# A change to a kernel

A Trainium2 kernel in raw Bass. Each change is traced through the code before it is run; then its result is given, and at the end why.

## The reference

~~~python
import numpy as np
import jax
import jax.numpy as jnp
def _softmax(x, axis=-1):
    return jax.nn.softmax(x, axis=axis)
def _gelu(x):
    return jax.nn.gelu(x, approximate=True)
def _silu(x):
    return jax.nn.silu(x)
def _sigmoid(x):
    return jax.nn.sigmoid(x)
def _layernorm(x, axis=-1, eps=1e-05):
    m = jnp.mean(x, axis=axis, keepdims=True)
    v = jnp.var(x, axis=axis, keepdims=True)
    return (x - m) / jnp.sqrt(v + eps)
def _scatter_add(tgt, idx, src, axis=0):
    return tgt.at[idx].add(src)
def _segment_sum(src, seg, n):
    return jax.ops.segment_sum(src, seg, n)
kernel_name = 'mk_prb_d1_jaxref_r8_9ae71d'
def setup_inputs(seed: int=0):
    np.random.seed(seed)
    _w = jnp.asarray
    def _L0_attn_setup():
        import jax, jax.numpy as jnp
        import numpy as np
        IN_DIM = 128
        OUT_DIM = 128
        key = jax.random.key(seed)
        ks = jax.random.split(key, 7)
        B, S = (4, 256)
        x = jax.random.normal(ks[0], (B, S, IN_DIM), dtype=jnp.float32)
        s = 1.0 / np.sqrt(IN_DIM)
        Wk = jax.random.uniform(ks[1], (OUT_DIM, IN_DIM), minval=-s, maxval=s, dtype=jnp.float32)
        Wq = jax.random.uniform(ks[2], (OUT_DIM, IN_DIM), minval=-s, maxval=s, dtype=jnp.float32)
        Wv = jax.random.uniform(ks[3], (OUT_DIM, IN_DIM), minval=-s, maxval=s, dtype=jnp.float32)
        bk = jax.random.uniform(ks[4], (OUT_DIM,), minval=-s, maxval=s, dtype=jnp.float32)
        bq = jax.random.uniform(ks[5], (OUT_DIM,), minval=-s, maxval=s, dtype=jnp.float32)
        bv = jax.random.uniform(ks[6], (OUT_DIM,), minval=-s, maxval=s, dtype=jnp.float32)
        return {'x': x, 'Wk': Wk, 'bk': bk, 'Wq': Wq, 'bq': bq, 'Wv': Wv, 'bv': bv}
    _L0_attn_in = _L0_attn_setup()
    def _L0_ffn_setup():
        import jax, jax.numpy as jnp
        import numpy as np
        D_MODEL = 128
        D_HIDDEN = 512
        NUM_BANKS = 16
        NUM_SELECTED = 2
        key = jax.random.key(seed)
        ks = jax.random.split(key, 7)
        s = 0.02
        return {'tensor': jax.random.normal(ks[0], (4, 128, D_MODEL), dtype=jnp.float32), 'Wr': jax.random.normal(ks[1], (D_MODEL, NUM_BANKS), dtype=jnp.float32) * s, 'br': jnp.zeros((NUM_BANKS,), dtype=jnp.float32), 'W1': jax.random.normal(ks[2], (NUM_BANKS, D_MODEL, D_HIDDEN), dtype=jnp.float32) * s, 'b1': jnp.zeros((NUM_BANKS, D_HIDDEN), dtype=jnp.float32), 'W2': jax.random.normal(ks[3], (NUM_BANKS, D_HIDDEN, D_MODEL), dtype=jnp.float32) * s, 'b2': jnp.zeros((NUM_BANKS, D_MODEL), dtype=jnp.float32)}
    _L0_ffn_in = _L0_ffn_setup()
    _d = {'L0_attn_x': _L0_attn_in['x'], 'L0_attn_Wk': _L0_attn_in['Wk'], 'L0_attn_bk': _L0_attn_in['bk'], 'L0_attn_Wq': _L0_attn_in['Wq'], 'L0_attn_bq': _L0_attn_in['bq'], 'L0_attn_Wv': _L0_attn_in['Wv'], 'L0_attn_bv': _L0_attn_in['bv'], 'L0_ffn_Wr': _L0_ffn_in['Wr'], 'L0_ffn_br': _L0_ffn_in['br'], 'L0_ffn_W1': _L0_ffn_in['W1'], 'L0_ffn_b1': _L0_ffn_in['b1'], 'L0_ffn_W2': _L0_ffn_in['W2'], 'L0_ffn_b2': _L0_ffn_in['b2']}
    _x0 = _d['L0_attn_x']
    _d['L0_attn_x'] = jax.random.normal(jax.random.fold_in(jax.random.key(seed), 1), (2, 1024, 128), dtype=_x0.dtype)
    del _x0
    return _d
def reference(L0_attn_x, L0_attn_Wk, L0_attn_bk, L0_attn_Wq, L0_attn_bq, L0_attn_Wv, L0_attn_bv, L0_ffn_Wr, L0_ffn_br, L0_ffn_W1, L0_ffn_b1, L0_ffn_W2, L0_ffn_b2):
    def _L0_attn_ref(x, Wk, bk, Wq, bq, Wv, bv):
        import jax, jax.numpy as jnp
        import numpy as np
        IN_DIM = 128
        OUT_DIM = 128
        k = jnp.einsum('bsi,oi->bso', x, Wk) + bk
        q = jnp.einsum('bsi,oi->bso', x, Wq) + bq
        v = jnp.einsum('bsi,oi->bso', x, Wv) + bv
        d = k.shape[-1]
        scores = jnp.einsum('bqd,bkd->bqk', q, k) * d ** (-0.5)
        S = x.shape[1]
        causal = jnp.tril(jnp.ones((S, S), dtype=bool))
        scores = jnp.where(causal, scores, -jnp.inf)
        attn = jax.nn.softmax(scores, axis=-1)
        return jnp.einsum('bqk,bkd->bqd', attn, v)
    def _L0_ffn_ref(tensor, Wr, br, W1, b1, W2, b2):
        import jax, jax.numpy as jnp
        import numpy as np
        D_MODEL = 128
        D_HIDDEN = 512
        NUM_BANKS = 16
        NUM_SELECTED = 2
        logits = jnp.einsum('bsd,de->bse', tensor, Wr) + br
        probs = jax.nn.softmax(logits, axis=-1)
        topv, topi = jax.lax.top_k(probs, NUM_SELECTED)
        gate = jnp.sum(jax.nn.one_hot(topi, NUM_BANKS, dtype=tensor.dtype) * topv[..., None], axis=-2)
        h = jax.nn.relu(jnp.einsum('bsd,edh->bseh', tensor, W1) + b1)
        y = jnp.einsum('bseh,ehm->bsem', h, W2) + b2
        out = jnp.einsum('bse,bsem->bsm', gate, y)
        return out
    x = L0_attn_x
    xn = _layernorm(x, axis=-1)
    x = x + _L0_attn_ref(xn, L0_attn_Wk, L0_attn_bk, L0_attn_Wq, L0_attn_bq, L0_attn_Wv, L0_attn_bv) + _L0_ffn_ref(xn, L0_ffn_Wr, L0_ffn_br, L0_ffn_W1, L0_ffn_b1, L0_ffn_W2, L0_ffn_b2)
    return x
_drawn_inputs = setup_inputs
def setup_inputs(seed=0):
    import zlib
    import numpy as np
    out = dict(_drawn_inputs(seed))
    spreads = {'L0_ffn_br': (0.0, 0.617), 'L0_ffn_b1': (0.0, 0.8), 'L0_ffn_b2': (0.0, 0.621)}
    factors = {'L0_attn_bk': 64.0,
     'L0_attn_bq': 30.672,
     'L0_ffn_Wr': 3.811,
     'L0_ffn_W1': 7.095,
     'L0_ffn_W2': 5.466,
     'L0_attn_Wq': 3.09}
    for name, (base, spread) in spreads.items():
        noise = np.random.default_rng([zlib.crc32(name.encode()), seed]).standard_normal(out[name].shape)
        drawn = base * np.exp(spread * noise) if base else spread * noise
        out[name] = jnp.asarray(drawn.astype(out[name].dtype))
    for name, factor in factors.items():
        out[name] = (out[name] * factor).astype(out[name].dtype)
    return out
~~~

## The kernel

This version passes the check below. Parts that the changes do not touch are left out, as marked.

~~~python
from contextlib import ExitStack
import concourse.bass as bass
from concourse import mybir
ALU = mybir.AluOpType
ACT = mybir.ActivationFunctionType
AX = mybir.AxisListType
F32 = mybir.dt.float32
F16 = mybir.dt.float16
I32 = mybir.dt.int32
P = 128
HUGE = 3.0e38
def attention_and_top2_experts(nc, x, Wk, bk, Wq, bq, Wv, bv, Wr, br, W1, b1, W2, b2, out):
    B, S, D = x.shape
    E = Wr.shape[1]
    HID = W1.shape[2]
    K = 2
    NT = B * S // P
    TB = S // P
    NCH = HID // P
    TILES = K * NT + E - 1
    EPS = 1e-5
    SCALE = float(D) ** -0.5
    G = 4
    NG = NT // G
    assert D == P and HID == NCH * P
    ROW = 2 * D + 4
# ... lines 27 to 31 left out
    RAW = 6
    WG = 2
    NST, NHB, NYB = 6, 3, 4
    XG = 12
# ... lines 36 to 42 stand in the diff
            return ctx.enter_context(nc.sbuf_tensor(name, shape, dt))
        def sem(name):
            return ctx.enter_context(nc.semaphore(name))
        xin = sb("xin", [P, NT, D], F32)
        xn = sb("xn", [P, NT, D], F32)
        xT = sb("xT", [P, NT * P], F32)
        qT = sb("qT", [P, NT * P], F32)
        kT = sb("kT", [P, NT * P], F32)
# ... lines 51 to 57 stand in the diff
        bvb = sb("bvb", [P, D], F32)
        b1rows = sb("b1rows", [P, HID], F32)
        b1parts = sb("b1parts", [P, HID], F16)
# ... lines 61 to 66 left out
        ident16 = sb("ident16", [P, P], F16)
        causal = sb("causal", [P, P], F32)
        before = sb("before", [P, P], F16)
        ones16 = sb("ones16", [P, P], F16)
# ... lines 71 to 83 stand in the diff
        slotrow = sb("slotrow", [P, K, NT], I32)
        cnt = sb("cnt", [P, E], I32)
        ntile = sb("ntile", [P, E], I32)
# ... lines 87 to 105 left out
        slot_space = sb("slot_space", [P, TILES * ROW], F16)
        slots = slot_space[:, :].rearrange("p (t c) -> p t c", t=TILES)
        rows = slot_space[:, 0:K * NT * ROW].rearrange("p (k t c) -> p k t c", k=K, t=NT)
# ... lines 109 to 111 left out
        ybuf = space[:, stage_w:stage_w + ybuf_w].bitcast(F32).rearrange("p (s d) -> p s d", s=NYB)
# ... lines 113 to 121 left out
        wqkvT = early(3 * D).rearrange("p (n d) -> p n d", n=3)
# ... lines 123 to 125 left out
        lg, lg2, hit, ex, incl, pos = (per_expert() for _ in range(6))
        oh = early(K * E * NT).rearrange("p (k e t) -> p k e t", k=K, e=E)
# ... lines 128 to 136 stand in the diff
            "p (k t c) -> p k t c", k=K, t=NT)
        wts_f = wts[:, :, :].rearrange("p e c -> p (e c)").bitcast(F32).rearrange("p (e c) -> p e c", e=E)
        stage_f = space[:, 0:stage_w].bitcast(F32).rearrange(
            "p (s c) -> p s c", s=NST)
        wts_i = wts[:, :, :].rearrange("p e c -> p (e c)").bitcast(I32).rearrange("p (e c) -> p e c", e=E)
        stage_i = space[:, 0:stage_w].bitcast(I32).rearrange("p (s c) -> p s c", s=NST)
        pS = [ctx.enter_context(nc.psum_tensor(f"pS{n}", [P, 1024], F32)) for n in range(2)]
        pT = [ctx.enter_context(nc.psum_tensor(f"pT{n}", [P, 512], F32)) for n in range(2)]
        pO = [ctx.enter_context(nc.psum_tensor(f"pO{n}", [P, 512], F32)) for n in range(2)]
# ... lines 146 to 154 left out
        blank_sent = sem("blank_sent")
        rows_sent = sem("rows_sent")
        slots_in = [sem(f"slots_in{n}") for n in range(NXG)]
        staged = [sem(f"staged{n}") for n in range(NST)]
        y_sent = [sem(f"y_sent{n}") for n in range(NYB)]
# ... lines 160 to 180 left out
        gap_done = sem("gap_done")
        ex_done = sem("ex_done")
# ... lines 183 to 199 left out
        pt_act = sem("pt_act")
        pt_dve = sem("pt_dve")
        o_done = sem("o_done")
        o_read = sem("o_read")
        xs_done = sem("xs_done")
        xs_copied = sem("xs_copied")
        l1_done = sem("l1_done")
        hi_done = sem("hi_done")
# ... lines 208 to 213 stand in the diff
        slots_v = slots_dram.rearrange("(p t) c -> p t c", p=P)
        pairs_v = pairs_dram.rearrange("(t p k) d -> p t k d", p=P, k=K)
# ... lines 216 to 219 left out
        def low_part(e):
            return wts[:, e, 0:4 * HID].rearrange("p (w a h) -> p w a h", w=2, a=2)[:, :, 1, :]
# ... lines 222 to 229 stand in the diff
        HIGH_LATE = {1: (14,), 3: (15,)}
        LOW_LATE = {1: (10,), 3: (11,), 5: (12,), 7: (13,), 9: (14,), 11: (15,)}
        def sums_bank(g):
            return pO[[t for t in SCALES if g in SCALES[t]][0] % 2]
        @block.sync
        def _(sp):
            def load_x(g):
                sp.dma_start(xin[:, G * g:G * g + G, :], x_v[:, G * g:G * g + G, :]).then_inc(x_in[g], 16)
            load_x(0)
            load_x(1)
            sp.dma_start(wr[:, :], Wr).then_inc(router_in, 16)
            load_x(2)
            sp.dma_start(brb[:, :], br.rearrange("(a e) -> a e", a=1).broadcast_to([P, E])).then_inc(router_in, 16)
            load_x(3)
            for n, w in enumerate((Wq, Wk, Wv)):
                sp.dma_start(wqkv[:, n, :], w).then_inc(proj_in, 16)
            sp.dma_start(bqk[:, 0:1], bq.rearrange("(p a) -> p a", a=1)).then_inc(proj_in, 16)
            sp.dma_start(bqk[:, 1:2], bk.rearrange("(p a) -> p a", a=1)).then_inc(proj_in, 16)
            def load_weights(n):
                if 2 * n >= RAW:
                    sp.wait_ge(wlo_done, 2 * n - RAW + 2)
                r = 2 * n % RAW
                sp.dma_start(raw[:, r:r + 2, 0, :], w1_v[:, 2 * n:2 * n + 2, :]).then_inc(w_in[n], 16)
                sp.dma_start(raw[:, r:r + 2, 1, :], w2_v[:, 2 * n:2 * n + 2, :]).then_inc(w_in[n], 16)
            load_weights(0)
            sp.dma_start(b1cols[:, :, :], b1.rearrange("e (p c) -> p e c", p=P)).then_inc(b1cols_in, 16)
            load_weights(1)
            load_weights(2)
            sp.dma_start(bvb[:, :], bv.rearrange("(a d) -> a d", a=1).broadcast_to([P, D])).then_inc(bias_in, 16)
# ... lines 259 to 273 stand in the diff
                e = nc.s_assert_within(
                    sp.value_load(expert[0:1, j:j + 1]), 0, min(j, E - 1),
                    skip_runtime_bounds_check_because="every expert has a tile")
                if j < E:
                    sp.wait_ge(wlo_done, j + 1)
                if j >= NST:
                    sp.wait_ge(y_done, j - NST + 1)
                sp.dma_start(stage_i[:, j % NST, :],
                             wts_i[:, bass.ds(e, 1), KIT_AT // 2:EW // 2].rearrange("p a c -> p (a c)")).then_inc(staged[j % NST], 16)
            for n in range(NYB):
                sp.wait_ge(y_sent[n], 16 * len(range(n, TILES, NYB)))
            for n in range(NYL):
                sp.dma_start(pairs[:, TYL * n:TYL * n + TYL, :, :],
                             pairs_v[:, TYL * n:TYL * n + TYL, :, :]).then_inc(pairs_in[n], 16)
            for n in range(NYL):
                sp.wait_ge(res_done, n + 1)
                sp.dma_start(out_v[:, TYL * n:TYL * n + TYL, :], xin[:, TYL * n:TYL * n + TYL, :]).then_inc(out_sent, 16)
            sp.wait_ge(out_sent, 16 * NYL)
        @block.gpsimd
        def _(pool):
            made = [0]
            def step(ins):
                made[0] += 1
                ins.then_inc(pool_step, 1)
                pool.wait_ge(pool_step, made[0])
            pool.memset(epsc[:, :], EPS)
            step(pool.memset(ident[:, :], 0.0))
# ... lines 301 to 308 stand in the diff
                pool.memset(rev[:, e, :], float(E - e))
            pool.memset(keep[:, :, 1:NT], 1.0)
            pool.memset(keep[:, :, 0:1], 0.0)
            pool.memset(ones16[:, :], 1.0)
            step(pool.memset(ones[:, :], 1.0))
# ... lines 314 to 320 stand in the diff
            pool.affine_select(out=causal[:, :], in_=causal[:, :], compare_op=ALU.is_ge, fill=-HUGE,
                               base=0, pattern=[[-1, P]], channel_multiplier=1)
# ... lines 323 to 325 left out
            pool.tensor_tensor(diag[:, :], diag[:, :], ident[:, 32:32 + E], ALU.add).then_inc(consts, 1)
            sel = wts[:, :, KIT_AT + SEL:KIT_AT + SEL + P]
            step(pool.memset(sel, 0.0))
            for half in range(2):
                step(pool.affine_select(out=sel, in_=sel, compare_op=ALU.not_equal, fill=1.0,
                                        base=-32 * half, pattern=[[-1, E], [0, P]], channel_multiplier=1))
            def high(n):
                e = POOL_HIGH[n]
                pool.wait_ge(scale_done, e // WG + 1)
                pool.tensor_tensor(high_part(e), raw[:, e % RAW, :, :],
                                   wscale[:, e:e + 1, None].broadcast_to([P, 2, HID]), ALU.mult).then_inc(whi_pool, 1)
            pool.wait_ge(bias_in, 16 * 3)
            for g in range(NG):
                pool.wait_ge(xn_done, g + 1)
                here = slice(G * g, G * g + G)
                pool.tensor_tensor(xin[:, here, :], xin[:, here, :], bvb[:, None, :].broadcast_to([P, G, D]),
                                   ALU.add).then_inc(xbv_done, 1)
            for n in range(2):
                high(n)
            pool.wait_ge(blank_sent, 16)
            pool.wait_ge(rows_done, NG)
            pool.wait_ge(slotrow_done, 1)
# ... lines 348 to 360 stand in the diff
        @block.scalar
        def _(act):
            act.wait_ge(ident_made, 1)
            def std_of(g):
                act.wait_ge(var_done, g + 1)
                nc.scalar.activation(std[:, G * g:G * g + G], mv[:, G * g:G * g + G, 1], ACT.Sqrt,
                                     bias=epsc[:, :]).then_inc(std_done, 1)
            def xT_copy(g):
                act.wait_ge(xT_done, g + 1)
                nc.scalar.copy(xT[:, G * P * g:G * P * (g + 1)], pT[g % 2][:, :]).then_inc(xT_copied, 1)
            def rows_hi(g):
                act.wait_ge(xn_done, g + 1)
                nc.scalar.copy(rows[:, 0, G * g:G * g + G, 0:D], xn[:, G * g:G * g + G, :]).then_inc(hi_rows, 1)
# ... lines 374 to 380 left out
            def squares(e):
                act.wait_ge(w_in[e // 2], 32)
                nc.scalar.activation(low_part(e), raw[:, e % RAW, :, :], ACT.Square, scale=16.0,
                                     accum_out=sumsq[:, e:e + 1]).then_inc(sq_done, 1)
# ... lines 385 to 387 left out
            nc.scalar.copy(wqkvT[:, :, :], pO[1][:, 0:3 * D].rearrange("p (n d) -> p n d", n=3)).then_inc(wT_copied, 1)
            act.wait_ge(proj_in, 16 * 5)
            for g in range(NG):
                for n, to in enumerate((qT, kT)):
                    act.wait_ge(proj_done, 3 * g + n + 1)
                    nc.scalar.activation(to[:, G * P * g:G * P * (g + 1)], pA(3 * g + n), ACT.Identity,
                                         bias=bqk[:, n:n + 1]).then_inc(proj_copied, 1)
                act.wait_ge(proj_done, 3 * g + 3)
                nc.scalar.copy(v[:, G * g:G * g + G, :],
                               pA(3 * g + 2).rearrange("p (t d) -> p t d", t=G)).then_inc(proj_copied, 1)
# ... lines 398 to 406 stand in the diff
                                     scale=wscale[:, e:e + 1]).then_inc(whi_act, 1)
            def softmax(t):
                n = (t % TB + 1) * P
                act.wait_ge(max_done, t + 1)
                if t >= 2:
                    act.wait_ge(pt_done, groups_until(t - 1))
                nc.scalar.activation(probs[:, t % 2, 0:n], pS[t % 2][:, 0:n], ACT.Exp, bias=negm[:, t:t + 1],
                                     scale=SCALE, accum_out=rsum[:, t:t + 1]).then_inc(exp_done, 1)
            def probsT_copy(t):
# ... lines 416 to 434 stand in the diff
            def xs_copy(j):
                act.wait_ge(xs_done, j + 1)
# ... lines 437 to 442 stand in the diff
                act.wait_ge(l1_done, j + 1)
                if j >= NHB:
                    act.wait_ge(l2_done, j - NHB + 1)
                nc.scalar.activation(hid[:, j % NHB, 0, :], pA(j), ACT.Relu).then_inc(hi_done, 1)
                for e in HIGH_LATE.get(j, ()):
# ... lines 448 to 453 stand in the diff
            def step(ins):
                made[0] += 1
                ins.then_inc(dve_step, 1)
                dve.wait_ge(dve_step, made[0])
            def moments(g):
                dve.wait_ge(x_in[g], 16)
                for t in range(G * g, G * g + G):
                    ins = dve.bn_stats(stats[:, t, :], xin[:, t, :])
                step(ins)
                for t in range(G * g, G * g + G):
                    ins = dve.bn_aggr(mv[:, t, :], stats[:, t, :])
                ins.then_inc(var_done, 1)
            def normalise(g):
                dve.wait_ge(std_done, g + 1)
                step(dve.reciprocal(rstd[:, G * g:G * g + G], std[:, G * g:G * g + G]))
                for t in range(G * g, G * g + G):
                    ins = dve.tensor_scalar(xn[:, t, :], xin[:, t, :], mv[:, t, 0:1], rstd[:, t:t + 1],
                                            ALU.subtract, ALU.mult)
                ins.then_inc(xn_done, 1)
            def rows_lo(g):
# ... lines 474 to 476 left out
                dve.tensor_copy(rows[:, 1, G * g:G * g + G, 0:2 * D],
                                rows[:, 0, G * g:G * g + G, 0:2 * D]).then_inc(rows_done, 1)
# ... lines 479 to 483 left out
            def scales(g):
                s = slice(WG * g, WG * g + WG)
                dve.wait_ge(sums_done, g + 1)
                step(dve.tensor_scalar(expo[:, s], sums_bank(g)[:, s].bitcast(I32), 1, None, ALU.logical_shift_right))
                step(dve.tensor_scalar(expo2[:, s], expo[:, s], float(127 << 22), None, ALU.add))
                step(dve.tensor_scalar(pw[:, s], expo2[:, s], 0xFF << 23, None, ALU.bitwise_and))
                dve.tensor_scalar(wscale[:, s].bitcast(I32), pw[:, s], -1.0, float((254 + 13) << 23), ALU.mult,
                                  ALU.add).then_inc(scale_done, 1)
                dve.scalar_tensor_tensor(out=wts_f[:, s, KIT_AT // 2 + CF], in0=pw[:, s].bitcast(F32),
                                         scalar=2.0 ** -26, in1=pw[:, s].bitcast(F32),
                                         op0=ALU.mult, op1=ALU.mult)
# ... lines 495 to 510 left out
            def by_token(a):
                return a.rearrange("p e t -> p t e")
# ... lines 513 to 515 left out
            for k, logits in enumerate((lg, lg2)):
# ... lines 517 to 520 left out
                if k == 0:
                    step(dve.scalar_tensor_tensor(out=lg2[:, :, :], in0=oh[:, 0, :, :], scalar=-HUGE,
                                                  in1=lg[:, :, :], op0=ALU.mult, op1=ALU.add))
                    step(dve.tensor_reduce(best[:, 1, :], by_token(lg2[:, :, :]), AX.X, ALU.max))
            dve.tensor_tensor(chosen[:, :, :], oh[:, 0, :, :], oh[:, 1, :, :], ALU.add).then_inc(chosen_done, 1)
# ... lines 526 to 531 stand in the diff
            def flat(a):
                return a.rearrange("p e t -> p (e t)")
            step(dve.tensor_tensor_scan(flat(incl[:, :, :]), flat(keep[:, :, :]), total, 0.0, ALU.mult, ALU.add))
            step(dve.tensor_tensor(flat(pos[:, :, :]), flat(incl[:, :, :]), total, ALU.subtract))
            step(dve.tensor_tensor(flat(pos[:, :, :]), flat(pos[:, :, :]), rank, ALU.add))
            step(dve.tensor_scalar(cnt[:, :], incl[:, :, NT - 1], 1.0, float(P - 1), ALU.max, ALU.add))
# ... lines 538 to 549 left out
            dve.scalar_tensor_tensor(out=slotrow[:, :, :], in0=posi[:, :, :], scalar=float(TILES),
                                     in1=posr[:, :, :], op0=ALU.mult, op1=ALU.add).then_inc(slotrow_done, 1)
            step(dve.tensor_tensor(past[:, :, :], cum[0:1, None, :].broadcast_to([1, TILES + 1, E]),
                                   tileno[0:1, :, None].broadcast_to([1, TILES + 1, E]), ALU.is_le))
            step(dve.tensor_reduce(expertf[:, :], past[:, :, :], AX.X, ALU.add))
# ... lines 555 to 564 stand in the diff
                else:
                    dve.wait_ge(whi_act, sum(a not in POOL_HIGH for a in range(e + 1)))
                dve.wait_ge(scale_done, e // WG + 1)
                dve.scalar_tensor_tensor(out=low_part(e), in0=raw[:, e % RAW, :, :], scalar=wscale[:, e:e + 1],
                                         in1=high_part(e), op0=ALU.mult, op1=ALU.subtract).then_inc(wlo_done, 1)
            def row_max(t):
                i = t % TB
                sc = pS[t % 2]
                dve.wait_ge(s_done, t + 1)
                if i:
                    step(dve.tensor_reduce(m0[:, t:t + 1], sc[:, 0:i * P], AX.X, ALU.max))
                step(dve.tensor_tensor_reduce(out=sc[:, i * P:(i + 1) * P], in0=sc[:, i * P:(i + 1) * P],
                                              in1=causal[:, :], scale=1.0, scalar=m0[:, t:t + 1] if i else -HUGE,
                                              op0=ALU.add, op1=ALU.max, accum_out=m1[:, t:t + 1]))
                dve.tensor_scalar(negm[:, t:t + 1], m1[:, t:t + 1], -SCALE, None, ALU.mult).then_inc(max_done, 1)
            def probsT_copy(t):
# ... lines 581 to 589 stand in the diff
                dve.wait_ge(o_done, t + 1)
                dve.wait_ge(xbv_done, t // G + 1)
                dve.scalar_tensor_tensor(out=xin[:, t, :], in0=pO[t % 2][:, 0:D], scalar=rinv[:, t:t + 1],
                                         in1=xin[:, t, :], op0=ALU.mult, op1=ALU.add).then_inc(o_read, 1)
            def b1_factors():
# ... lines 595 to 619 stand in the diff
                if j >= NYB:
                    dve.wait_ge(y_sent[j % NYB], 16 * (j // NYB))
                dve.scalar_tensor_tensor(out=ybuf[:, j % NYB, :], in0=pO[j % 2][:, 0:D],
                                         scalar=stage_f[:, j % NST, CF:CF + 1],
                                         in1=stage_f[:, j % NST, B2F:B2F + D],
                                         op0=ALU.mult, op1=ALU.add).then_inc(y_done, 1)
            for j in range(TILES):
# ... lines 627 to 631 left out
                    y_of(j - 2)
                for e in LOW_LATE.get(j, ()):
# ... lines 634 to 647 stand in the diff
        def _(pe):
            pe.wait_ge(ident_made, 1)
            def weight_sums(g, z):
                pe.wait_ge(sq_done, WG * z)
                if g:
                    pe.wait_ge(scale_done, g)
                s = slice(WG * g, WG * z)
                pe.matmul(sums_bank(g)[:, s], ones[:, :], sumsq[:, s], start=True, stop=False)
                pe.matmul(sums_bank(g)[:, s], ones[:, :], b1sum[:, s], start=False, stop=True).then_inc(sums_done, z - g)
            def x_transposes(g):
# ... lines 658 to 660 left out
                for i in range(G):
                    ins = pe.transpose(pT[g % 2][:, i * P:(i + 1) * P], xn[:, G * g + i, :], ident[:, :])
                ins.then_inc(xT_done, 1)
            def router(g):
                pe.wait_ge(xT_copied, g + 1)
                for t in range(G * g, G * g + G):
                    ins = pe.matmul(pO[0][:, t * E:(t + 1) * E], xT[:, t * P:(t + 1) * P], wr[:, :],
                                    start=True, stop=True)
                ins.then_inc(logits_done, 1)
# ... lines 670 to 676 left out
            for n in range(3):
                ins = pe.transpose(pO[1][:, n * D:(n + 1) * D], wqkv[:, n, :], ident[:, :])
            ins.then_inc(wT_done, 1)
# ... lines 680 to 684 left out
            for g in range(NG):
                cols = slice(G * P * g, G * P * (g + 1))
                for n in range(3):
                    if 3 * g + n >= 4:
                        pe.wait_ge(proj_copied, 3 * g + n - 3)
                    if n < 2:
                        ins = pe.matmul(pA(3 * g + n), wqkvT[:, n, :], xT[:, cols], start=True, stop=True)
                    else:
                        for i in range(G):
                            t = G * g + i
                            ins = pe.matmul(pA(3 * g + 2)[:, i * D:(i + 1) * D], xT[:, t * P:(t + 1) * P],
                                            wqkvT[:, 2, :], start=True, stop=True)
                    ins.then_inc(proj_done, 1)
# ... lines 698 to 704 left out
            def scores(t):
                n = (t % TB + 1) * P
                if t >= 2:
                    pe.wait_ge(exp_done, t - 1)
                if t == 0:
                    pe.wait_ge(proj_copied, 3 * NG)
                at = t // TB * S
                for a in range(0, n, 512):
                    z = min(a + 512, n)
                    ins = pe.matmul(pS[t % 2][:, a:z], qT[:, t * P:(t + 1) * P], kT[:, at + a:at + z],
                                    start=True, stop=True)
                ins.then_inc(s_done, 1)
            def probs_transposes(t):
                pe.wait_ge(exp_done, t + 1)
                if t >= 1:
                    pe.wait_ge(pt_act, t)
                    second = sum(u % TB + 1 > G for u in range(t))
                    if second:
                        pe.wait_ge(pt_dve, second)
                for a in range(0, t % TB + 1, G):
                    for j in range(a, min(a + G, t % TB + 1)):
                        ins = pe.transpose(pT[a // G][:, (j - a) * P:(j - a + 1) * P],
                                           probs[:, t % 2, j * P:(j + 1) * P], ident[:, :])
                    ins.then_inc(pt_done, 1)
            def attend(t):
                i = t % TB
                pe.wait_ge(pt_act, t + 1)
                if i + 1 > G:
# ... lines 733 to 764 stand in the diff
            def expert_of(j):
                return nc.s_assert_within(
# ... lines 767 to 776 left out
            def result_waits(r):
                pe.wait_ge(lo_done, r + 1)
                if r >= 2:
                    pe.wait_ge(y_done, r - 1)
            def hidden(j, e, r):
# ... lines 782 to 789 left out
                for c in range(NCH):
# ... lines 791 to 795 left out
                    ins = pe.matmul(to, w_lo, x_hi, start=False, stop=(c == NCH - 1), skip_group_check=True)
# ... lines 797 to 805 left out
                ins.then_inc(l1_done, 1)
                if r is not None:
                    last.then_inc(l2_done, 1)
                return after
            slot_transposes(0)
# ... lines 811 to 817 stand in the diff
                if j + 2 < TILES:
                    slot_transposes(j + 2)
            for r in (TILES - 2, TILES - 1):
                result_waits(r)
# ... lines 822 to 827 stand in the diff
    import numpy as np
    import concourse.bacc as bacc
# ... lines 830 to 841 left out
~~~

## The check

Each version is built for the chip and then run in the instruction-level simulator with its race detector on. The run must end, and the outputs must be finite and agree with the reference within bounds. A version can fail by a data race, a semaphore race, a deadlock, NaN or inf, wrong values, a read of memory that it has not written, or a refusal by the build. The simulator fills memory that was never written with NaN and refuses most reads of bytes that still belong to an earlier tile. The race detector takes semaphore waits and drains, with what follows from them, as order. Queue order serves between TensorE's matmuls and transposes, except in the row-tile case below; on another engine it does not order a compute instruction's write after an earlier compute instruction's read, whatever the distance. It also counts as data races, when nothing orders them, two engines on one PSUM bank and 32-partition quadrant, reads included; two matmuls from different row tiles of one tiling mode into one bank and quadrant; and two Pool instructions in which different Q7 cores both read or both write the same 16 partitions, the cores being counted from each operand's start partition. A wait on an engine's compute instruction covers its earlier compute instructions. Most reads of SBUF or PSUM bytes last written under another tensor's name are refused, padding included.

## Change 1, to the kernel above

~~~diff
--- before.py
+++ after.py
@@ -36,7 +36,8 @@
     NXG = -(-TILES // XG)
     NYL = 4
     TYL = NT // NYL
-    slots_dram = nc.dram_tensor("slots_dram", (P * TILES, ROW), F16).ap()
+    LATE = 2
+    slots_dram = nc.dram_tensor("slots_dram", (P * TILES, ROW // 2), I32).ap()
     pairs_dram = nc.dram_tensor("pairs_dram", (NT * P * K, D), F32).ap()
     with ExitStack() as ctx:
         def sb(name, shape, dt):
@@ -51,7 +52,7 @@
         v = sb("v", [P, NT, D], F32)
         wts = sb("wts", [P, E, EW], F16)
         raw = sb("raw", [P, RAW, 2, HID], F32)
-        probsT = sb("probsT", [P, 2, G * P], F32)
+        probsT0 = sb("probsT0", [P, 2, G * P], F32)
         wr = sb("wr", [P, E], F32)
         brb = sb("brb", [P, E], F32)
         bqk = sb("bqk", [P, 2], F32)
@@ -71,13 +72,12 @@
         ones = sb("ones", [P, P], F32)
         tileno = sb("tileno", [P, TILES + 1], F32)
         scratch_i = sb("scratch_i", [P, TILES + 1], I32)
-        blank = sb("blank", [P, ROW], F16)
+        blank = sb("blank", [P, ROW // 2], I32)
         chosen = sb("chosen", [P, E, NT], F16)
         best = sb("best", [P, K, NT], F32)
         pick = sb("pick", [P, NT], F32)
         exsum = sb("exsum", [P, NT], F32)
         gap = sb("gap", [P, NT], F32)
-        gate = sb("gate", [P, K, NT], F32)
         posk = sb("posk", [P, K, NT], F32)
         posi = sb("posi", [P, K, NT], I32)
         posr = sb("posr", [P, K, NT], I32)
@@ -128,9 +128,12 @@
         past = early((TILES + 1) * E, 1).rearrange("p (t e) -> p t e", e=E)
         hid = xT[:, 0:hid_w // 2].bitcast(F16).rearrange("p (s a h) -> p s a h", s=NHB, a=2)
         xslot = xT[:, hid_w // 2:(hid_w + xslot_w) // 2].bitcast(F16).rearrange("p (s c) -> p s c", s=3)
+        probsT = [probsT0, xT[:, 0:2 * G * P].rearrange("p (a n) -> p a n", a=2)]
         probs = xn[:, :, :].rearrange("p t d -> p (t d)").rearrange("p (a n) -> p a n", a=2)
         pairs = raw[:, 0:4, :, :].rearrange("p r w h -> p (r w h)").rearrange(
             "p (t k d) -> p t k d", k=K, d=D)
+        slots_f = slot_space[:, :].bitcast(F32).rearrange("p (t c) -> p t c", t=TILES)
+        rows_f = slot_space[:, 0:K * NT * ROW].bitcast(F32).rearrange("p (k t c) -> p k t c", k=K, t=NT)
         slots_i = slot_space[:, :].bitcast(I32).rearrange(
             "p (t c) -> p t c", t=TILES)
         rows_i = slot_space[:, 0:K * NT * ROW].bitcast(I32).rearrange(
@@ -208,6 +211,7 @@
         lo_done = sem("lo_done")
         l2_done = sem("l2_done")
         y_done = sem("y_done")
+        y_gated = sem("y_gated")
         res_done = sem("res_done")
         x_v = x.rearrange("b (t p) d -> p (b t) d", p=P)
         out_v = out.rearrange("b (t p) d -> p (b t) d", p=P)
@@ -222,8 +226,8 @@
         block = ctx.enter_context(nc.Block())
         def groups_until(t):
             return sum(-(-(u % TB + 1) // G) for u in range(t))
-        SQUARES = {3: (6,), 4: (7,), 5: (8,), 6: (9,), 8: (10,), 9: (11,), 10: (12,), 11: (13,), 12: (14,), 13: (15,)}
-        SCALES = {-1: (0, 1, 2), 6: (3,), 8: (4,), 11: (5,), 13: (6,), 15: (7,)}
+        SQUARES = {3: (6,), 4: (7,), 5: (8,), 6: (9,), 8: (10,), 9: (11,), 10: (12,), 11: (13,), 12: (14, 15)}
+        SCALES = {-1: (0, 1, 2), 5: (3,), 7: (4,), 10: (5,), 12: (6,), 13: (7,)}
         HIGH = {0: (2,), 1: (3,), 2: (4,), 3: (5,), 6: (6,), 7: (7,), 8: (8,), 9: (9,)}
         LOW = {0: (0, 1), 1: (2,), 2: (3,), 3: (4,), 4: (5,), 7: (6,), 8: (7,), 9: (8,), 10: (9,)}
         POOL_HIGH = (0, 1, 10, 11, 12, 13)
@@ -259,15 +263,17 @@
             sp.wait_ge(blank_made, 1)
             for at in (0, 32):
                 sp.dma_start(b1rows[at:at + E, :], b1).then_inc(bias_in, 16)
-            sp.dma_start(slots_v, blank[:, None, :].broadcast_to([P, TILES, ROW])).then_inc(blank_sent, 16)
+            sp.dma_start(slots_v, blank[:, None, :].broadcast_to([P, TILES, ROW // 2])).then_inc(blank_sent, 16)
             sp.dma_start(wts_f[:, :, KIT_AT // 2 + B2F:KIT_AT // 2 + B2F + D],
                          b2.rearrange("(a e) d -> a e d", a=1).broadcast_to([P, E, D])).then_inc(b2_in, 16)
-            for n in range(RAW // 2, E // 2):
+            for n in range(RAW // 2, E // 2 - 1):
                 load_weights(n)
             sp.wait_ge(rows_sent, 16 * K * NT)
             for n in range(NXG):
+                if n == 1:
+                    load_weights(E // 2 - 1)
                 a, z = XG * n, min(XG * n + XG, TILES)
-                sp.dma_start(slots[:, a:z, :], slots_v[:, a:z, :]).then_inc(slots_in[n], 16)
+                sp.dma_start(slots_i[:, a:z, :], slots_v[:, a:z, :]).then_inc(slots_in[n], 16)
             sp.wait_ge(expert_done, 1)
             sp.wait_ge(b2_in, 16)
             for j in range(TILES):
@@ -301,8 +307,8 @@
             pool.affine_select(out=ident[:, :], in_=ident[:, :], compare_op=ALU.not_equal, fill=1.0,
                                base=0, pattern=[[-1, P]], channel_multiplier=1).then_inc(ident_made, 1)
             pool.memset(b1rows[:, :], 0.0)
-            step(pool.memset(blank[:, :], 0.0))
-            pool.iota(blank[:, :].bitcast(I32)[:, D:D + 1], pattern=[[0, 1]], base=1 << 20,
+            step(pool.memset(blank[:, :].bitcast(F32), 0.0))
+            pool.iota(blank[:, D:D + 1], pattern=[[0, 1]], base=1 << 20,
                       channel_multiplier=0).then_inc(blank_made, 1)
             pool.memset(before[:, :], 1.0)
             for e in range(E):
@@ -314,7 +320,7 @@
             pool.affine_select(out=before[:, :], in_=before[:, :], compare_op=ALU.is_gt, fill=0.0,
                                base=0, pattern=[[1, P]], channel_multiplier=-1)
             for k in range(K):
-                pool.iota(rows_i[:, k, :, D:D + 2], pattern=[[K * P, NT], [0, 2]], base=k, channel_multiplier=K)
+                pool.iota(rows_i[:, k, :, D:D + 1], pattern=[[K * P, NT], [0, 1]], base=k, channel_multiplier=K)
             pool.memset(causal[:, :], 0.0)
             step(pool.iota(scratch_i[:, :], pattern=[[1, TILES + 1]], base=0, channel_multiplier=0))
             pool.tensor_copy(tileno[:, :], scratch_i[:, :])
@@ -348,13 +354,13 @@
             for t in range(NT):
                 for k in range(K):
                     pool.indirect_dma_start(slots_dram, bass.IndirectOffsetOnAxis(ap=slotrow[:, k, t:t + 1], axis=0),
-                                            rows[:, k, t, :], None).then_inc(rows_sent, 16)
+                                            rows_i[:, k, t, :], None).then_inc(rows_sent, 16)
             for n in range(2, len(POOL_HIGH)):
                 high(n)
             for n in range(NXG):
                 pool.wait_ge(slots_in[n], 16)
             for j in range(TILES):
-                pool.wait_ge(y_done, j + 1)
+                pool.wait_ge(y_gated, j + 1)
                 pool.indirect_dma_start(pairs_dram, bass.IndirectOffsetOnAxis(ap=slots_i[:, j, D:D + 1], axis=0),
                                         ybuf[:, j % NYB, :], None, bounds_check=NT * P * K - 1,
                                         oob_is_err=False).then_inc(y_sent[j % NYB], 16)
@@ -398,9 +404,10 @@
                 if g < 2:
                     squares(2 * g + 2)
                     squares(2 * g + 3)
-            act.wait_ge(gap_done, 1)
-            nc.scalar.activation(ex[:, :, :], ex[:, :, :], ACT.Exp)
-            nc.scalar.activation(gap[:, :], gap[:, :], ACT.Exp).then_inc(ex_done, 1)
+                if g == 0:
+                    act.wait_ge(gap_done, 1)
+                    nc.scalar.activation(ex[:, :, :], ex[:, :, :], ACT.Exp)
+                    nc.scalar.activation(gap[:, :], gap[:, :], ACT.Exp).then_inc(ex_done, 1)
             def high(e):
                 act.wait_ge(scale_done, e // WG + 1)
                 nc.scalar.activation(high_part(e), raw[:, e % RAW, :, :], ACT.Copy,
@@ -416,19 +423,23 @@
                 u = groups_until(t)
                 n = min(t % TB + 1, G) * P
                 act.wait_ge(pt_done, u + 1)
-                if t >= 1:
-                    act.wait_ge(o_done, t)
-                nc.scalar.copy(probsT[:, 0, 0:n], pT[0][:, 0:n]).then_inc(pt_act, 1)
-            softmax(0)
-            softmax(1)
-            for t in range(NT):
-                probsT_copy(t)
-                for e in SQUARES.get(t, ()):
-                    squares(e)
-                if t + 2 < NT:
-                    softmax(t + 2)
-                for e in HIGH.get(t, ()):
-                    high(e)
+                if t >= 2:
+                    act.wait_ge(o_done, t - 1)
+                nc.scalar.copy(probsT[t % 2][:, 0, 0:n], pT[0][:, 0:n]).then_inc(pt_act, 1)
+            def attention(a, z):
+                softmax(a)
+                softmax(a + 1)
+                probsT_copy(a)
+                for t in range(a, z):
+                    if t + 1 < z:
+                        probsT_copy(t + 1)
+                    if t + 2 < z:
+                        softmax(t + 2)
+                    for e in SQUARES.get(t, ()):
+                        squares(e)
+                    for e in HIGH.get(t, ()):
+                        high(e)
+            attention(0, NT - LATE)
             act.wait_ge(b1s_done, 1)
             nc.scalar.activation(b1parts[0:32 + E, :], b1rows[0:32 + E, :], ACT.Copy,
                                  scale=b1s[0:32 + E, :]).then_inc(b1hi_done, 1)
@@ -437,6 +448,11 @@
                 if j >= 3:
                     act.wait_ge(l1_done, j - 2)
                 nc.scalar.copy(xslot[:, j % 3, :], pT[j % 2][:, :].bitcast(F16)[:, 0:2 * D]).then_inc(xs_copied, 1)
+            def gated(r):
+                act.wait_ge(y_done, r + 1)
+                act.wait_ge(slots_in[r // XG], 16)
+                nc.scalar.activation(ybuf[:, r % NYB, :], ybuf[:, r % NYB, :], ACT.Copy,
+                                     scale=slots_f[:, r, D + 1:D + 2]).then_inc(y_gated, 1)
             xs_copy(0)
             xs_copy(1)
             for j in range(TILES):
@@ -448,6 +464,11 @@
                     high(e)
                 if j + 2 < TILES:
                     xs_copy(j + 2)
+                if j >= 3:
+                    gated(j - 3)
+            for r in range(TILES - 3, TILES):
+                gated(r)
+            attention(NT - LATE, NT)
         @block.vector
         def _(dve):
             made = [0]
@@ -526,6 +547,10 @@
             dve.tensor_tensor(ex[:, :, :], lg[:, :, :], over_experts(best[:, 0, :]), ALU.subtract)
             dve.tensor_tensor(gap[:, :], best[:, 1, :], best[:, 0, :], ALU.subtract).then_inc(gap_done, 1)
             scales(0)
+            dve.wait_ge(ex_done, 1)
+            step(dve.tensor_reduce(exsum[:, :], by_token(ex[:, :, :]), AX.X, ALU.add))
+            step(dve.reciprocal(rows_f[:, 0, :, D + 1], exsum[:, :]))
+            dve.tensor_tensor(rows_f[:, 1, :, D + 1], rows_f[:, 0, :, D + 1], gap[:, :], ALU.mult)
             dve.wait_ge(ranks_done, 1)
             rank = pO[0][:, 0:E * NT]
             total = pO[0][:, E * NT:2 * E * NT]
@@ -555,10 +580,6 @@
             dve.tensor_scalar(expert[:, :], expertf[:, :], float(E - 1), None, ALU.min).then_inc(expert_done, 1)
             scales(1)
             scales(2)
-            dve.wait_ge(ex_done, 1)
-            step(dve.tensor_reduce(exsum[:, :], by_token(ex[:, :, :]), AX.X, ALU.add))
-            step(dve.reciprocal(gate[:, 0, :], exsum[:, :]))
-            dve.tensor_tensor(gate[:, 1, :], gate[:, 0, :], gap[:, :], ALU.mult)
             def low(e):
                 if e in POOL_HIGH:
                     dve.wait_ge(whi_pool, POOL_HIGH.index(e) + 1)
@@ -581,9 +602,9 @@
                 if t % TB + 1 > G:
                     n = (t % TB + 1 - G) * P
                     dve.wait_ge(pt_done, groups_until(t) + 2)
-                    if t >= 1:
-                        dve.wait_ge(o_done, t)
-                    dve.tensor_copy(probsT[:, 1, 0:n], pT[1][:, 0:n]).then_inc(pt_dve, 1)
+                    if t >= 2:
+                        dve.wait_ge(o_done, t - 1)
+                    dve.tensor_copy(probsT[t % 2][:, 1, 0:n], pT[1][:, 0:n]).then_inc(pt_dve, 1)
             def attended(t):
                 dve.wait_ge(exp_done, t + 1)
                 step(dve.reciprocal(rinv[:, t:t + 1], rsum[:, t:t + 1]))
@@ -595,25 +616,29 @@
                 dve.wait_ge(consts, 2)
                 step(dve.tensor_tensor(b1tmp[0:32 + E, :], wscale[0:32 + E, :], diag[0:32 + E, :], ALU.mult))
                 dve.tensor_reduce(b1s[0:32 + E, :], b1tmp[0:32 + E, :], AX.X, ALU.add).then_inc(b1s_done, 1)
-            row_max(0)
-            row_max(1)
-            for t in range(NT):
-                for g in SCALES.get(t, ()):
-                    scales(g)
-                probsT_copy(t)
-                if t + 2 < NT:
-                    row_max(t + 2)
-                if t:
-                    attended(t - 1)
-                for e in LOW.get(t, ()):
-                    low(e)
-                if t == max(SCALES):
-                    b1_factors()
+            def attention(a, z):
+                row_max(a)
+                row_max(a + 1)
+                probsT_copy(a)
+                for t in range(a, z):
+                    if t + 2 < z:
+                        row_max(t + 2)
+                    if t + 1 < z:
+                        probsT_copy(t + 1)
+                    for g in SCALES.get(t, ()):
+                        scales(g)
+                    if t > a:
+                        attended(t - 1)
+                    for e in LOW.get(t, ()):
+                        low(e)
+                    if t == max(SCALES):
+                        b1_factors()
+                attended(z - 1)
+            attention(0, NT - LATE)
             dve.wait_ge(b1hi_done, 1)
             dve.scalar_tensor_tensor(out=b1parts[32:32 + E, :], in0=b1rows[32:32 + E, :],
                                      scalar=b1s[32:32 + E, :], in1=b1parts[32:32 + E, :], op0=ALU.mult,
                                      op1=ALU.subtract).then_inc(b1_done, 1)
-            attended(NT - 1)
             def y_of(j):
                 dve.wait_ge(l2_done, j + 1)
                 dve.wait_ge(staged[j % NST], 16 * (j // NST + 1))
@@ -634,14 +659,13 @@
                     low(e)
             y_of(TILES - 2)
             y_of(TILES - 1)
+            attention(NT - LATE, NT)
             for n in range(NYL):
                 dve.wait_ge(pairs_in[n], 16)
+                here = slice(TYL * n, TYL * n + TYL)
                 for k in range(K):
-                    for t in range(TYL * n, TYL * n + TYL):
-                        ins = dve.scalar_tensor_tensor(out=xin[:, t, :], in0=pairs[:, t, k, :],
-                                                       scalar=gate[:, k, t:t + 1], in1=xin[:, t, :],
-                                                       op0=ALU.mult, op1=ALU.add)
-                    if k == 0:
+                    ins = dve.tensor_tensor(xin[:, here, :], xin[:, here, :], pairs[:, here, k, :], ALU.add)
+                    if k + 1 < K:
                         step(ins)
                 ins.then_inc(res_done, 1)
         @block.tensor
@@ -733,32 +757,37 @@
                     pe.wait_ge(pt_dve, sum(u % TB + 1 > G for u in range(t + 1)))
                 if t >= 2:
                     pe.wait_ge(o_read, t - 1)
+                if t >= NT - LATE:
+                    pe.wait_ge(y_done, TILES)
                 if t == 0:
                     pe.wait_ge(slotrow_done, 1)
                 for g in SCALES.get(t if t != 1 else -1, ()):
                     pe.wait_ge(scale_done, g + 1)
                 for j in range(i + 1):
-                    ins = pe.matmul(pO[t % 2][:, 0:D], probsT[:, j // G, j % G * P:(j % G + 1) * P],
+                    ins = pe.matmul(pO[t % 2][:, 0:D], probsT[t % 2][:, j // G, j % G * P:(j % G + 1) * P],
                                     v[:, t // TB * TB + j, :], start=(j == 0), stop=(j == i))
                 ins.then_inc(o_done, 1)
-            scores(0)
-            scores(1)
-            probs_transposes(0)
-            scores(2)
-            for t in range(NT):
-                if t + 1 < NT:
-                    probs_transposes(t + 1)
-                attend(t)
-                if t + 3 < NT:
-                    scores(t + 3)
-                for g in SCALES.get(t + 1, ()):
-                    pe.wait_ge(o_read, t)
-                    weight_sums(g, g + 1)
+            def attention(a, z):
+                scores(a)
+                scores(a + 1)
+                probs_transposes(a)
+                if a + 2 < z:
+                    scores(a + 2)
+                for t in range(a, z):
+                    if t + 1 < z:
+                        probs_transposes(t + 1)
+                    for g in SCALES.get(t, ()):
+                        pe.wait_ge(o_read, t - 1)
+                        weight_sums(g, g + 1)
+                    if t + 3 < z:
+                        scores(t + 3)
+                    attend(t)
+            attention(0, NT - LATE)
             def slot_transposes(j):
                 if j % XG == 0:
                     pe.wait_ge(slots_in[j // XG], 16)
                 if j < 2:
-                    pe.wait_ge(pt_act, NT)
+                    pe.wait_ge(pt_act, NT - LATE)
                 to = pT[j % 2][:, :].bitcast(F16)
                 pe.transpose(to[:, 0:D], slots[:, j, 0:D], ident16[:, :])
                 pe.transpose(to[:, D:2 * D], slots[:, j, D:2 * D], ident16[:, :]).then_inc(xs_done, 1)
@@ -811,7 +840,7 @@
             slot_transposes(1)
             pe.wait_ge(expert_done, 1)
             pe.wait_ge(b1_done, 1)
-            pe.wait_ge(o_read, NT)
+            pe.wait_ge(o_read, NT - LATE)
             e = expert_of(0)
             for j in range(TILES):
                 e = hidden(j, e, j - 2 if j >= 2 else None)
@@ -822,6 +851,7 @@
                 for c in range(NCH):
                     last = result(r, c)
                 last.then_inc(l2_done, 1)
+            attention(NT - LATE, NT)
 _INS = ["L0_attn_x", "L0_attn_Wk", "L0_attn_bk", "L0_attn_Wq", "L0_attn_bq", "L0_attn_Wv", "L0_attn_bv",
         "L0_ffn_Wr", "L0_ffn_br", "L0_ffn_W1", "L0_ffn_b1", "L0_ffn_W2", "L0_ffn_b2"]
 def kernel(**inputs):
~~~

### Trace

1. Hunks in order.
- Constants: `LATE = 2`; `slots_dram` becomes I32, ROW // 2 = 130 words (ROW = 260).
- `probsT` is renamed `probsT0`; `blank` becomes I32; `gate` is removed.
- `probsT = [probsT0, xT[:, 0:2 * G * P]...]`, so copy 1 is xT columns 0..1023; `slots_f` and `rows_f` are F32 views of `slot_space`.
- New semaphore `y_gated`; new SQUARES and SCALES.
- SP: the weight load for pair 7 moves behind slots load 0; the slot DMAs use I32.
- Pool: blank's memset and iota; the rows iota writes one word; the scatter uses `rows_i`; the y scatter waits on `y_gated`.
- ACT: the exps move to g == 0; `attention(a, z)`; `gated(r)` scales `ybuf` in place.
- DVE: gates are written into `rows_f` early; the attention loop is split; the residual becomes an add.
- PE: split attention, weight sums before `attend`, waits on NT - LATE, `y_done` before the late attends.

2. Slot row layout. Words 0..127 hold the 256 F16 values, word 128 the id, word 129 the gate. The iota writes `D:D + 1`; DVE writes `rows_f[:, k, :, D + 1]` for k = 0 and 1. Every word of a row therefore has a writer under `slot_space`. Blank rows get 0.0 everywhere and then 1<<20 in word 128, with `step` between the memset and the iota. DMA dtypes agree on both sides, I32 to I32, so no cast arises on the SP queue, where the Trainium skill's DMA page allows none.

3. Is the gate in memory before the scatter reads it? DVE: wait `ex_done`, reduce (step), reciprocal (step), multiply. The multiply has no increment, but `slotrow_done` is incremented by a later DVE instruction and Pool has `pool.wait_ge(slotrow_done, 1)`. That wait covers the earlier instruction. The iota on Pool precedes several `step` waits.

4. Moved exps. At ACT g = 0 the queue blocks on `gap_done`. DVE increments it before `scales(0)`, and the sums of groups 1 and 2 need six squares, the last two at ACT g = 1. The cycle would need `gap_done` behind the sums; it is not. DVE waits `ex_done` only after `scales(0)`, and ACT's exps at g = 0 need nothing from DVE later than `gap_done`. `gap_done` depends on the router's logits; PE's placement of router calls is left out, but those logits do not need projection results.

5. Attention order, first trips. ACT: softmax 0, 1, copy 0, then copy 1, softmax 2. DVE: row_max 0, 1, then row_max 2. PE: scores 0, 1, transposes 0, scores 2 (waits `exp_done` 1), transposes 1 (`exp_done` 2, `pt_act` 1), scores 3 (`exp_done` 2), attend 0. Softmax 2 needs row_max 2, which needs scores 2, already issued ahead. No cycle. General trip t: transposes(t+1) need softmax(t+1) from ACT trip t-1, and copy(t+1) needs `o_done` t, that is attend(t-1), from PE trip t-1.

6. Two probsT copies. Copy t writes `probsT[t % 2]` after `o_done` >= t - 1, so attend(t-2), its last reader, has finished. ACT and DVE both carry this wait. `probs_transposes(t + 1)` overwrites `pT` only after `pt_act` t+1 and the matching `pt_dve` count.

7. xT alias at the start. Copy 1 first writes xT columns 0..511, read by the projections. ACT waits `pt_done`, incremented by transposes issued after the projections; matmuls complete in order, so the reads are over. DVE's first odd use, t = 5, waits `pt_done` likewise.

8. xT alias against `hid`. `hid` starts at column 0. Attend(13) reads copy 1; ACT's Relu writes `hid` after `l1_done`, a PE instruction after attend(13). The low half on DVE follows that too. At the end, copy 15 writes xT after `pt_done` of transposes 15, which follow all result matmuls; `result_waits` required `lo_done` 47. Both directions are ordered, and all names are `xT`.

9. Scale schedule. Group 3 at t = 5 uses pO[1]: `weight_sums` waits `o_read` 4, attended(3) being the last pO[1] reader, and squares 6, 7 run at ACT trips 3, 4. Attend(5) waits `scale_done` 4. Group 4, t = 7: squares 9 at trip 6. Group 5, t = 10, pO[0]: `o_read` 9 covers attended(8); squares 11 at trip 9. Group 6, t = 12: squares 13 at 11. Group 7, t = 13, pO[1]: `o_read` 12 covers attended(11); squares 14, 15 at ACT trip 12.

10. Can squares 14 hang on the weight load? `load_weights(7)` waits `wlo_done` 10; low(9) is DVE trip 10, high(9) ACT trip 9 with `scale_done` 5 from trip 7. SP ahead of it waits `rows_sent` 512; Pool issues those scatters before its high(10), needing only early semaphores. Slots groups 1..3 come later, before any FFN consumer. Squares 10 and 12 need `wlo_done` 6 and 8, DVE trips 4 and 8. `max(SCALES)` is 13, inside the first part, so `b1_factors` runs once and before ACT's `b1s_done` wait can matter.

11. FFN ring with `gated`. DVE y_of(r) writes `ybuf[r % 4]`; ACT waits `y_done` r+1 and `slots_in`, rewrites in place, increments `y_gated`; Pool scatters; DVE reuses after `y_sent`. ACT at trip j runs gated(j-3), needing y_of(j-3), issued at DVE trip j-1. xs_copy(j+2) ahead of it needs hidden(j), whose result needs `y_done` j-3, i.e. y_of(j-4), which needs gated(j-8). No cycle. The tail gates 44..46. The [P, 1] F32 scale has the form of the existing `wscale` operand, and scale pointers are legal for ACTIVATE.

12. Late attention. Scores 14 overwrite pS[0] after result 46, whose `lo_done` wait covers the readers of the hidden sums. Transposes 14 wait `exp_done` 15, issued on ACT after the last xs_copy, freeing both pT banks. Attend 14 and 15 wait `y_done` 47, so pO is no longer read by y_of. `LOW.get`, `SQUARES.get`, `SCALES.get` are empty at 14, 15. First hidden tile: `pt_act` 14, `o_read` 14 match attention(0, 14). Whether an omitted line aliases qT, kT or v is not shown; `stage_i` in `space` is already filled during attention, so that buffer does not share with them.

13. Residual. Attended(14), (15) now come after the last y_of, so `pairs_in` no longer covers their xin writes. Does the n = 3 add race with them? It reads xin tiles 12..15. At n = 0 the k = 0 add passes `step`, whose wait on a DVE instruction later than attended(15) covers it. The n = 0 add itself touches tiles 0..3, long finished. Inside each n, `step` separates k = 0 from k = 1. `res_done` then orders the store.

14. Values: gate·(y) summed over k equals the former gated add; ids out of bounds still drop blank rows. Nothing found fails. The riskiest access is the late xin read after attended(15), closed by `step(ins)` at n = 0; next is copy 1 over `hid`, closed by the `pt_done` wait. A pass is expected, with the omitted lines the remaining doubt.

Verdict before the run: it passes the check (chance of passing: 83 in 100).

### Result

The version passed the check.

## Why change 1 passed

A near version produced NaN or inf:

~~~text
NonfiniteError: slot_space has 4 nan elements, 0.01201923076923077%
~~~

From that version to this one:

~~~diff
--- before.py
+++ after.py
@@ -38,5 +38,5 @@
     TYL = NT // NYL
     LATE = 2
-    slots_dram = nc.dram_tensor("slots_dram", (P * TILES, ROW), F16).ap()
+    slots_dram = nc.dram_tensor("slots_dram", (P * TILES, ROW // 2), I32).ap()
     pairs_dram = nc.dram_tensor("pairs_dram", (NT * P * K, D), F32).ap()
     with ExitStack() as ctx:
@@ -73,5 +73,5 @@
         tileno = sb("tileno", [P, TILES + 1], F32)
         scratch_i = sb("scratch_i", [P, TILES + 1], I32)
-        blank = sb("blank", [P, ROW], F16)
+        blank = sb("blank", [P, ROW // 2], I32)
         chosen = sb("chosen", [P, E, NT], F16)
         best = sb("best", [P, K, NT], F32)
@@ -264,5 +264,5 @@
             for at in (0, 32):
                 sp.dma_start(b1rows[at:at + E, :], b1).then_inc(bias_in, 16)
-            sp.dma_start(slots_v, blank[:, None, :].broadcast_to([P, TILES, ROW])).then_inc(blank_sent, 16)
+            sp.dma_start(slots_v, blank[:, None, :].broadcast_to([P, TILES, ROW // 2])).then_inc(blank_sent, 16)
             sp.dma_start(wts_f[:, :, KIT_AT // 2 + B2F:KIT_AT // 2 + B2F + D],
                          b2.rearrange("(a e) d -> a e d", a=1).broadcast_to([P, E, D])).then_inc(b2_in, 16)
@@ -274,5 +274,5 @@
                     load_weights(E // 2 - 1)
                 a, z = XG * n, min(XG * n + XG, TILES)
-                sp.dma_start(slots[:, a:z, :], slots_v[:, a:z, :]).then_inc(slots_in[n], 16)
+                sp.dma_start(slots_i[:, a:z, :], slots_v[:, a:z, :]).then_inc(slots_in[n], 16)
             sp.wait_ge(expert_done, 1)
             sp.wait_ge(b2_in, 16)
@@ -308,6 +308,6 @@
                                base=0, pattern=[[-1, P]], channel_multiplier=1).then_inc(ident_made, 1)
             pool.memset(b1rows[:, :], 0.0)
-            step(pool.memset(blank[:, :], 0.0))
-            pool.iota(blank[:, :].bitcast(I32)[:, D:D + 1], pattern=[[0, 1]], base=1 << 20,
+            step(pool.memset(blank[:, :].bitcast(F32), 0.0))
+            pool.iota(blank[:, D:D + 1], pattern=[[0, 1]], base=1 << 20,
                       channel_multiplier=0).then_inc(blank_made, 1)
             pool.memset(before[:, :], 1.0)
@@ -355,5 +355,5 @@
                 for k in range(K):
                     pool.indirect_dma_start(slots_dram, bass.IndirectOffsetOnAxis(ap=slotrow[:, k, t:t + 1], axis=0),
-                                            rows[:, k, t, :], None).then_inc(rows_sent, 16)
+                                            rows_i[:, k, t, :], None).then_inc(rows_sent, 16)
             for n in range(2, len(POOL_HIGH)):
                 high(n)
~~~

Word 129 of each slot row now holds an fp32 gate (`rows_f[:, 0, :, D + 1]`, `rows_f[:, 1, :, D + 1]`). The easiest break is moving that word as two F16 values. Its low half is arbitrary mantissa bits, and where the five bits in F16's exponent place are all ones, the half reads as NaN, or inf if the rest are zero.

The near version sent `rows[:, k, t, :]`, an F16 view. Its message says 4 NaN elements, 0.01201923076923077%, so the checked operand has 33280 elements: 128 partitions × `ROW` = 260, exactly one scatter's source. The message names `slot_space` but no instruction, so the scatter is likely, fixed by that count. About one low half in 32 has all-ones exponent bits, so about 4 in 128 rows, which fits.

Here the scatter sends `rows_i[:, k, t, :]` into an I32 `slots_dram`, and the reload uses `slots_i[:, a:z, :]`: the same bytes as integers, which have no NaN. The gate is next read as fp32, through `slots_f[:, r, D + 1:D + 2]`. The F16 transposes read only columns 0 to 255, outside the gate.

The finiteness rule comes from the message and the check. By the DMA page an F16 to F16 copy casts nothing, so the near version's bytes would likely survive on a chip (not run).

The trace in hindsight. Step 2 came nearest: it placed the gate in word 129 and saw I32 on both sides, but justified it only by the absence of a cast. It did not ask what an F16 view would make of fp32 bits, which is what the near run shows. Step 7 is false in "Copy 1 first writes xT columns 0..511": at t = 1, `n = min(t % TB + 1, G) * P` is 256, so columns 0..255; the ordering argument stands. The other recounted numbers agree. Step 4's "six squares" rests on a left-out `weight_sums` call. Step 12 left aliases of qT, kT and v open; the pass settles that doubt for the simulator only.

To carry over. When fp32 data is packed into a buffer that other code views as F16, check the dtype of every DMA that carries those bytes: under this checker, halves of valid fp32 numbers can count as NaN, while an integer view carries them unchanged.
